# A change to a kernel

A Trainium2 kernel in raw Bass. Each change is traced through the code before it is run; then its result is given, and at the end why.

## The inputs

From the reference program:

~~~python
kernel_name = 'mk_gnn_ffn_d1_gnn_r8_95a2b8'
~~~

The reference program's inputs, by name, type and shape:

~~~text
x: float32 [12500, 256]
src: int32 [200000]
dst: int32 [200000]
edge_weight: float32 [200000]
L0_gnn_eps: float32 [1]
L0_gnn_W1: float32 [256, 256]
L0_gnn_b1: float32 [256]
L0_gnn_g1: float32 [256]
L0_gnn_be1: float32 [256]
L0_gnn_W2: float32 [256, 256]
L0_gnn_b2: float32 [256]
L0_gnn_g2: float32 [256]
L0_gnn_be2: float32 [256]
L0_ffn_W1: float32 [256, 1024]
L0_ffn_b1: float32 [1024]
L0_ffn_Wg: float32 [1024, 8]
L0_ffn_bg: float32 [8]
L0_ffn_Wd: float32 [8, 1024, 256]
L0_ffn_bd: float32 [8, 256]
~~~

## The kernel

This version passes the check below. Parts that the changes do not touch are left out, as marked.

~~~python
from contextlib import ExitStack
import concourse.bass as bass
from concourse import mybir
F32 = mybir.dt.float32
BF16 = mybir.dt.bfloat16
I32 = mybir.dt.int32
ALU = mybir.AluOpType
ACT = mybir.ActivationFunctionType
AX = mybir.AxisListType
P = 128
N = 12500
E = 200000
D = 256
DH = D // P
HID = 1024
KC = HID // P
NE = 8
EPS = 1e-5
CH = 4
CN = CH * P
NCH = -(-N // CN)
NPAD = NCH * CN
LAST = NCH - 1
DUMMY = NPAD
ROWS = NPAD + P
STREAMS = 4
# ... lines 27 to 33 left out
PAIRS = -(-ETILES // (2 * G))
GROUPS = 2 * PAIRS
FULL_BLOCKS = E // (P * P)
# ... lines 37 to 44 stand in the diff
STRAY = NOWHERE + P
REGION_ROWS = STRAY + CN
PAY_X = HID
PAY_GATE = HID + D
PAY_TOKEN = PAY_GATE + NE
# ... lines 50 to 57 stand in the diff
class Steps:
    def __init__(self, eng, sem):
        self.eng, self.sem, self.n = eng, sem, 0
    def restart(self):
        self.eng.sem_clear(self.sem)
        self.n = 0
    def link(self, ins):
        self.n += 1
        ins.then_inc(self.sem, 1)
        self.eng.wait_ge(self.sem, self.n)
# ... lines 68 to 72 left out
    for _ in range(3):
# ... lines 74 to 76 left out
class Memory:
    def __init__(self, nc, ctx, phase):
        self.nc, self.ctx, self.phase = nc, ctx, phase
    def sb(self, name, shape, dt=F32):
        return self.ctx.enter_context(self.nc.sbuf_tensor(f"{self.phase}_{name}", shape, dt))
    def ps(self, name, shape, dt=F32):
        return self.ctx.enter_context(self.nc.psum_tensor(f"{self.phase}_{name}", shape, dt))
    def sem(self, name):
        return self.ctx.enter_context(self.nc.semaphore(f"{self.phase}_{name}"))
def prepare(nc, c, x, src, dst, weight, gnn_eps, table, accs, halves, edge_cols, bases, flag):
    with ExitStack() as ctx:
# ... lines 88 to 91 left out
        stats = m.sb("stats", [P, CH, 6])
# ... lines 93 to 138 left out
        steps_sem = m.sem("steps")
        def chunk(t, i):
            return t[ds(i * CN, CN), :].rearrange("(j p) f -> p j f", p=P)
        def blocks(a):
            return a[0:FULL_BLOCKS * P * P].rearrange("(b q e) -> q b e", q=P, e=P)
        with nc.Block() as block:
            @block.sync
            def _(sp):
# ... lines 147 to 155 left out
                def load(i, s):
                    sp.dma_start(xt[:, s, :, :], chunk(x, i)).then_inc(x_in[s], 16)
# ... lines 158 to 166 left out
                sp.dma_start(xt[:, 0, 0:full, :],
                             x[LAST * CN:LAST * CN + full * P, :].rearrange("(j p) f -> p j f", p=P)).then_inc(x_in[0], 16)
                sp.dma_start(xt[0:part, 0, full, :], x[N - part:N, :]).then_inc(x_in[0], 16)
                sp.wait_ge(zero_set, 1)
                for t in accs[1:]:
                    sp.dma_start(t.rearrange("(p r) f -> p (r f)", p=P).rearrange("p (z w) -> p z w", z=ZRUNS),
                                 zeros[:].unsqueeze(1).to_broadcast([P, ZRUNS, ROWS * D // P // ZRUNS])).then_inc(zero_out, 16)
                for t in (table, accs[0]):
                    sp.dma_start(t[NPAD:ROWS, :], zeros[:, 0:D]).then_inc(zero_out, 16)
# ... lines 176 to 179 left out
                sp.wait_ge(zero_out, 16 * (STREAMS - 1 + 2))
                sp.wait_ge(half_out, 32)
            @block.gpsimd
            def _(pool):
                for t in (nsrc, ndst, nw):
                    pool.memset(t[:, FULL_BLOCKS:EB, :], 0).then_inc(pads_set, 1)
                pool.dma_start(eps_in[:], gnn_eps.partition_broadcast(P)).then_inc(eps_sem, 16)
                pool.memset(zeros[:], 0.0).then_inc(zero_set, 1)
                pool.iota(ramp[:], [[1, P]], base=0, channel_multiplier=-1).then_inc(iotas, 1)
                pool.iota(line[:], [[1, P]], base=0, channel_multiplier=0).then_inc(iotas, 1)
                pool.iota(down[:], [[0, 1]], base=0, channel_multiplier=1).then_inc(iotas, 1)
                pool.iota(rev[:], [[-1, NE]], base=NE, channel_multiplier=0).then_inc(iotas, 1)
            @block.scalar
            def _(act):
                act.wait_ge(consts, 1)
                def turn(i, s, before):
# ... lines 196 to 198 left out
                    act.dma_start(chunk(table, i), xn[:, s]).then_inc(xn_out[s], 16)
                    if not isinstance(i, int) or i >= 2:
                        act.wait_ge(own_out[s], 16 * before)
                    act.activation(own[:, s], xn[:, s], ACT.Identity, scale=eps1[:, 0:1]).then_inc(own_ready, 1)
                    act.wait_ge(own_ready, i + 1)
                    act.dma_start(chunk(accs[0], i), own[:, s]).then_inc(own_out[s], 16)
# ... lines 205 to 210 left out
                for s in range(2):
                    act.wait_ge(xn_out[s], 16 * (LAST // 2 + 1 - s))
                    act.wait_ge(own_out[s], 16 * (LAST // 2 + 1 - s))
            @block.vector
            def _(dve):
# ... lines 216 to 227 left out
                dve.tensor_scalar(eps1[:], eps_in[:], 1.0, None, ALU.add).then_inc(consts, 1)
# ... lines 229 to 236 left out
                dve.sem_inc(half_ready, 1)
                steps.link(dve.tensor_scalar(nhalf[:], nsrc[:], P - 1, None, ALU.bitwise_and))
                steps.link(dve.tensor_copy(nlo[:], nhalf[:]))
                dve.sem_inc(half_ready, 1)
                dve.tensor_copy(nf[:], nsrc[:]).then_inc(flat_ready, 1)
                dve.tensor_copy(ng[:], ndst[:]).then_inc(flat_ready, 1)
                def turn(i, s, before):
                    steps.restart()
                    dve.wait_ge(x_in[s], 16 * (before + 1) if not isinstance(i, int) or i < LAST else 16 * (before + 2))
# ... lines 246 to 251 left out
                    dve.tensor_scalar(var[:], mv[:, s, :, 1:2], EPS, None, ALU.add).then_inc(var_ready, 1)
                    dve.wait_ge(std_ready, i + 1)
                    steps.link(dve.reciprocal(rstd[:], std[:, s]))
                    if not isinstance(i, int) or i >= 2:
                        dve.wait_ge(xn_out[s], 16 * before)
# ... lines 257 to 266 left out
                dve.wait_ge(xn_ready, LAST)
# ... lines 268 to 274 left out
                dve.sem_inc(turned_free, 1)
# ... lines 276 to 294 left out
                dve.tensor_reduce(bad1[:], bad[:].rearrange("p g t -> p (g t)"), AX.X, ALU.add).then_inc(bad_ready, 1)
# ... lines 296 to 299 left out
            def _(pe):
                def turn(to, a):
                    for b in range(EB):
                        last = pe.transpose(to[:, b * P:(b + 1) * P], a[:, b, :], c.ident[:])
                    last.then_inc(turned_ready, 1)
                pe.wait_ge(flat_ready, 2)
                turn(turned, nf)
                turn(turned2, ng)
                pe.wait_ge(turned_free, 1)
                turn(turned, nw)
                pe.wait_ge(turned_free, 2)
                pe.matmul(turned2[:, 0:EGROUPS], c.ones[0:1, :],
                          dcol[0:1, :].rearrange("p (g t) -> p g t", t=G)[:, :, 0],
                          start=True, stop=True).then_inc(turned_ready, 1)
                pe.wait_ge(bad_ready, 1)
                pe.matmul(turned[:, 0:1], c.ones[:, :], bad1[:, :], start=True, stop=True).then_inc(flag_sum, 1)
def add_edges(nc, c, table, accs, halves, edge_cols, bases, flag):
    with ExitStack() as ctx:
# ... lines 318 to 323 left out
        earlier = m.sb("earlier", [P, G, P])
# ... lines 325 to 344 left out
        added = [m.sem(f"added{k}") for k in range(STREAMS)]
# ... lines 346 to 349 left out
        steps_sem = m.sem("steps")
        QUADS = G // 2
        PER = G // STREAMS
        def later(i, by):
            return not isinstance(i, int) or i >= by
# ... lines 355 to 360 left out
        with nc.Block() as block:
            @block.sync
            def _(sp):
                general = sp.value_load(flag[0:1, 0:1], min_val=0, max_val=1)
                def load_rows(i, s):
                    if later(i, 2):
                        sp.wait_ge(rows_done, i - 1)
                    sp.dma_start(rows[:, s, :], halves[:, ds(i * GE, GE)]).then_inc(rows_in[s], 16)
                def group(i, s, fast):
                    load_rows(i, s)
                    if fast:
                        if later(i, 2):
                            sp.wait_ge(sums_done, QUADS * (i - 1))
                            sp.sem_inc(sp_turn, 1)
                        base = sp.value_load(bases[0:1, ds(i, 1)], min_val=0, max_val=N - 1)
                        sp.dma_start(window[:, s, :], table[ds(base, P), :]).then_inc(window_in[s], 16)
# ... lines 377 to 384 left out
            def _(pool):
                general = pool.value_load(flag[0:1, 0:1], min_val=0, max_val=1)
                def gather(i, s):
# ... lines 388 to 390 left out
                    pool.sem_inc(pool_turn, 1)
# ... lines 392 to 396 left out
                def group(i, s, fast):
                    if not fast:
                        gather(i, s)
                    for t in range(G):
# ... lines 401 to 404 left out
                        if later(i, 1) or t >= STREAMS:
                            pool.wait_ge(added[t % STREAMS], 16 * (PER * i + t // STREAMS))
                        pool.sem_inc(pool_turn, 1)
# ... lines 408 to 411 left out
                        ).then_inc(added[t % STREAMS], 16)
# ... lines 413 to 419 left out
            def _(dve):
                general = dve.value_load(flag[0:1, 0:1], min_val=0, max_val=1)
                steps = Steps(dve, steps_sem)
                def group(i, s, fast):
# ... lines 424 to 451 left out
                    dve.sem_inc(target_ready, 1)
# ... lines 453 to 457 left out
            def _(pe):
# ... lines 459 to 511 left out
            def _(act):
                general = act.value_load(flag[0:1, 0:1], min_val=0, max_val=1)
                def group_mix(i, s):
# ... lines 515 to 517 left out
                    act.activation(mix[:, s], ps_mix[:, :, :], ACT.Copy).then_inc(mix_ready, 1)
                def group_sums(i, s):
                    for q in range(QUADS):
# ... lines 521 to 524 left out
                        act.activation(sums[:, s, 2 * q:2 * q + 2, :], ps_sums[:, q, :, :], ACT.Copy).then_inc(sums_ready, 1)
# ... lines 526 to 538 left out
        self.ident = m.sb("ident", [P, P])
        self.before = m.sb("before", [P, P])
        self.after = m.sb("after", [P, P], BF16)
# ... lines 542 to 548 left out
def linear(nc, c, accs, w1, b1, g1, be1, w2, b2, g2, be2, hid, scale, shift):
    with ExitStack() as ctx:
        m = Memory(nc, ctx, "lin")
        parts = m.sb("parts", [P, 2, STREAMS, CH, D])
# ... lines 553 to 559 stand in the diff
        sh1 = m.sb("sh1", [P, DH])
        tmp = m.sb("tmp", [P, DH])
        ps_t = m.ps("ps_t", [P, 2, DH, CN])
        ps_h = m.ps("ps_h", [P, 2, DH, CN])
# ... lines 564 to 570 stand in the diff
        hid_ready = m.sem("hid_ready")
        var_ready = m.sem("var_ready")
        std_ready = m.sem("std_ready")
        norm_ready = m.sem("norm_ready")
        act_turn = m.sem("act_turn")
# ... lines 576 to 583 stand in the diff
            with eng.Fori(1, LAST // 2, 1) as i:
                chunk(2 * i, 0, i)
                chunk(2 * i + 1, 1, i)
            chunk(LAST, 0, LAST // 2)
        def second(i):
            return not isinstance(i, int) or i >= 2
        with nc.Block() as block:
            @block.sync
            def _(sp):
                for a, (w, vs) in enumerate(((w1, (b1, g1, be1)), (w2, (b2, g2, be2)))):
                    sp.dma_start(w_sb[:, a, :, :], w.rearrange("(k p) o -> p k o", p=P)).then_inc(params_in, 16)
                    for b, v in enumerate(vs):
                        for h in range(DH):
                            sp.dma_start(vec[:, a, b, h:h + 1], v[h * P:(h + 1) * P].rearrange("(p o) -> p o", o=1)).then_inc(params_in, 16)
                def chunk(i, s, before):
                    if second(i):
                        sp.wait_ge(turned, i - 1)
                        sp.sem_inc(sp_turn, 1)
                    for k in range(STREAMS):
# ... lines 603 to 634 stand in the diff
                    steps.link(ins)
                    dve.tensor_scalar(tmp[:], mv[:, :, 1], EPS, None, ALU.add).then_inc(var_ready, 1)
                    dve.wait_ge(std_ready, a + 1)
# ... lines 638 to 640 left out
                    steps.link(dve.tensor_tensor(sh[:], vec[:, a, 2, :], tmp[:], ALU.subtract))
                    dve.sem_inc(norm_ready, 1)
                dve.wait_ge(params_in, 16 * 2 * (1 + 3 * DH))
# ... lines 644 to 650 stand in the diff
            def _(pe):
                pe.wait_ge(params_in, 16 * 2 * (1 + 3 * DH))
                def turn(i, s):
                    pe.wait_ge(sum_ready, i + 1)
                    if second(i):
                        pe.wait_ge(hT_ready, i - 1)
                    for h in range(DH):
                        for j in range(CH):
                            ins = pe.transpose(ps_t[:, s, h, j * P:(j + 1) * P], parts[:, s, 0, j, h * P:(h + 1) * P], c.ident[:])
                    ins.then_inc(turned, 1)
                def layer(i, s, a, base):
                    pe.wait_ge(hT_ready, base + i + 1)
                    if base or second(i):
                        pe.wait_ge(hid_ready, DH * (base + i - 1))
# ... lines 665 to 680 left out
                with pe.Fori(0, LAST // 2, 1) as i:
                    layer(2 * i, 1, 1, NCH)
                    layer(2 * i + 1, 0, 1, NCH)
                layer(LAST, 1, 1, NCH)
            @block.scalar
            def _(act):
                act.wait_ge(params_in, 16 * 2 * (1 + 3 * DH))
                def keep_turned(i, s):
                    act.wait_ge(turned, i + 1)
                    if second(i):
                        act.wait_ge(hid_done, DH * (i - 1))
                    act.activation(hT[:, s], ps_t[:, s], ACT.Copy).then_inc(hT_ready, 1)
                def keep_hidden(i, s, a, base):
# ... lines 694 to 706 stand in the diff
                keep_turned(1, 1)
                keep_hidden(0, 0, 0, 0)
                with act.Fori(1, LAST // 2, 1) as i:
# ... lines 710 to 713 left out
                keep_turned(LAST, 0)
                keep_hidden(LAST - 1, 1, 0, 0)
                keep_hidden(LAST, 0, 0, 0)
# ... lines 717 to 720 left out
                with act.Fori(0, LAST // 2, 1) as i:
                    norm(2 * i + 1, 0)
                    keep_hidden(2 * i, 1, 1, NCH)
                    norm(2 * i + 2, 1)
                    keep_hidden(2 * i + 1, 0, 1, NCH)
# ... lines 726 to 732 stand in the diff
        wg_sb = m.sb("wg_sb", [P, KC, NE])
        b_sb = m.sb("b_sb", [P, KC])
        bg_sb = m.sb("bg_sb", [P, NE])
        out2 = m.sb("out2", [P, DH, CN])
        xt = m.sb("xt", [P, CH, D])
        x2 = m.sb("x2", [P, 2, CH, D])
        xn = m.sb("xn", [P, CH, D])
        xnT = m.sb("xnT", [P, 2, DH, CN])
        act_h = m.sb("act_h", [P, KC, CN])
        pay = m.sb("pay", [P, 2, CH, PAY])
        stats = m.sb("stats", [P, CH, 6])
        mv = m.sb("mv", [P, CH, 2])
# ... lines 745 to 750 stand in the diff
        chosen = m.sb("chosen", [P, CH, NE])
        chosen16 = m.sb("chosen16", [P, CH, NE], BF16)
        token = m.sb("token", [P, CH])
# ... lines 754 to 763 left out
        ps_x = m.ps("ps_x", [P, CH, D])
        ps_h = m.ps("ps_h", [P, 2, CN])
# ... lines 766 to 776 stand in the diff
        xn_ready = m.sem("xn_ready")
        xn_turned = m.sem("xn_turned")
# ... lines 779 to 783 left out
        logit_done = m.sem("logit_done")
        chosen_ready = m.sem("chosen_ready")
        place_done = m.sem("place_done")
        where_ready = m.sem("where_ready")
# ... lines 788 to 791 left out
        steps_sem = m.sem("steps")
        PARAMS = 3 + KC
        def all_chunks(eng, chunk):
            chunk(0, 0, 0)
            chunk(1, 1, 0)
            with eng.Fori(1, LAST // 2, 1) as i:
                chunk(2 * i, 0, i)
                chunk(2 * i + 1, 1, i)
            chunk(LAST, 0, LAST // 2)
        def later(i, by=1):
            return not isinstance(i, int) or i >= by
        def is_last(i):
            return isinstance(i, int) and i == LAST
        with nc.Block() as block:
            @block.sync
            def _(sp):
                def load(i):
                    if later(i):
                        sp.wait_ge(moments_ready, i)
                    sp.dma_start(xt[:, 0, :], x[ds(i * CN, P), :]).then_inc(x_in, 16)
                    if is_last(i):
                        part = N - LAST * CN - P
                        sp.dma_start(xt[0:part, 1, :], x[N - part:N, :]).then_inc(x_in, 16)
                    else:
                        sp.dma_start(xt[:, 1:CH, :], x[ds(i * CN + P, CN - P), :].rearrange("(j p) f -> p j f", p=P)).then_inc(x_in, 16)
                load(0)
                sp.dma_start(w_sb[:], w1.rearrange("(k p) o -> p k o", p=P)).then_inc(params_in, 16)
                sp.dma_start(wg_sb[:], wg.rearrange("(k p) o -> p k o", p=P)).then_inc(params_in, 16)
                sp.dma_start(bg_sb[:], bg.partition_broadcast(P)).then_inc(params_in, 16)
# ... lines 821 to 829 stand in the diff
                pool.iota(first_i[:], [[CAP, PAIRS_E], [CAP - 1, 2]], base=0, channel_multiplier=0).then_inc(iotas, 1)
                pool.iota(sign_i[:], [[0, PAIRS_E], [-2, 2]], base=1, channel_multiplier=0).then_inc(iotas, 1)
                def send(i, s):
                    pool.wait_ge(where_ready, i + 1)
                    pool.wait_ge(x2_copied, i + 1)
                    pool.sem_inc(pool_turn, 1)
                    for j in range(CH):
                        pool.indirect_dma_start(
                            out=regions[:, :],
# ... lines 839 to 841 left out
                def chunk(i, s, before):
                    if later(i):
                        send(i - 1, 1 - s)
                    if later(i, 2):
                        pool.wait_ge(sent[s], 16 * CH * before)
                    pool.wait_ge(moments_ready, i + 1)
                    pool.sem_inc(pool_turn, 1)
                    pool.tensor_copy(pay[:, s, :, PAY_X:PAY_X + D], x2[:, s]).then_inc(x2_copied, 1)
                all_chunks(pool, chunk)
                send(LAST, 0)
                for s in range(2):
                    pool.wait_ge(sent[s], 16 * CH * (LAST // 2 + 1 - s))
            @block.scalar
            def _(act):
                act.wait_ge(params_in, 16 * PARAMS)
                def second_output(i):
                    if later(i):
# ... lines 859 to 865 stand in the diff
                    act.wait_ge(xn_turned, i + 1)
                    act.activation(xnT[:, s], ps_x[:].rearrange("p c f -> p (c f)").rearrange("p (k n) -> p k n", k=DH),
                                   ACT.Copy).then_inc(xnT_ready, 1)
                def chunk(i, s, before):
                    if not is_last(i):
                        second_output(i + 1)
                    for k in range(KC):
                        act.wait_ge(h_done, KC * i + k + 1)
# ... lines 874 to 879 stand in the diff
            @block.vector
            def _(dve):
# ... lines 882 to 886 left out
                steps.link(dve.tensor_scalar(stray[:], token[:], float(STRAY), None, ALU.add))
                steps.link(dve.tensor_copy(first[:], first_i[:]))
                wide = [P, CH, NE]
                def residual(i, s):
# ... lines 891 to 901 left out
                    dve.sem_inc(moments_ready, 1)
# ... lines 903 to 910 left out
                def keep_back(i, s, k, before):
                    if k == 0 and later(i, 2):
                        dve.wait_ge(sent[s], 16 * CH * before)
                    dve.wait_ge(back_done, KC * i + k + 1)
                    dve.tensor_copy(pay[:, s, :, k * P:(k + 1) * P], ps_b[:, k % 2, :, :]).then_inc(back_ready, 1)
                def choose(i, s):
                    gates = pay[:, s, :, PAY_GATE:PAY_GATE + NE]
                    dve.wait_ge(logit_done, i + 1)
                    steps.link(dve.tensor_tensor(logit[:], ps_gate, bg_sb[:].unsqueeze(1).to_broadcast(wide), ALU.add))
                    steps.link(dve.tensor_reduce(best[:], logit[:], AX.X, ALU.max))
                    steps.link(dve.tensor_tensor(gates, logit[:], best[:].unsqueeze(2).to_broadcast(wide), ALU.subtract))
                    dve.tensor_copy(pay[:, s, :, PAY_TOKEN], token[:])
                    steps.link(dve.scalar_tensor_tensor(key[:], gates, 0.0, c.rev[:].unsqueeze(1).to_broadcast(wide),
                                                        ALU.is_ge, ALU.mult))
                    steps.link(dve.tensor_reduce(best[:], key[:], AX.X, ALU.max))
                    steps.link(dve.tensor_tensor(chosen[:], key[:], best[:].unsqueeze(2).to_broadcast(wide), ALU.is_equal))
                    if is_last(i):
                        steps.link(dve.tensor_scalar(real[:], token[:], float(N), None, ALU.is_lt))
                        steps.link(dve.tensor_tensor(chosen[:], chosen[:], real[:].unsqueeze(2).to_broadcast(wide), ALU.mult))
                    dve.tensor_tensor(chosen16[:], chosen[:], sign[:].unsqueeze(1).to_broadcast(wide), ALU.mult).then_inc(chosen_ready, 1)
                    steps.link(dve.tensor_scalar(token[:], token[:], float(CN), None, ALU.add))
                def find_places(i, s):
# ... lines 933 to 935 left out
                    if is_last(i):
                        steps.link(dve.tensor_reduce(where[:], place[:], AX.X, ALU.add))
                        steps.link(dve.tensor_scalar(real[:], real[:], -1.0, 1.0, ALU.mult, ALU.add))
                        steps.link(dve.tensor_tensor(real[:], real[:], stray[:], ALU.mult))
                        steps.link(dve.tensor_tensor(where_i[:, s, :], where[:], real[:], ALU.add))
                    else:
                        steps.link(dve.tensor_reduce(where[:], place[:], AX.X, ALU.add))
                        steps.link(dve.tensor_copy(where_i[:, s, :], where[:]))
                    steps.link(dve.tensor_tensor(first[:], first[:], ps_place[:, CH, :], ALU.add))
                    dve.sem_inc(where_ready, 1)
                def chunk(i, s, before):
                    steps.restart()
                    if not is_last(i):
# ... lines 949 to 966 stand in the diff
            def _(pe):
                pe.wait_ge(params_in, 16 * PARAMS)
                def turn_back(i):
                    pe.wait_ge(out2_ready, i + 1)
                    if later(i):
                        pe.wait_ge(xnT_ready, i)
                    for j in range(CH):
                        for k in range(DH):
                            ins = pe.transpose(ps_x[:, j, k * P:(k + 1) * P], out2[:, k, j * P:(j + 1) * P], c.ident[:])
                    ins.then_inc(turned_back, 1)
                def turn_xn(i):
                    pe.wait_ge(xn_ready, i + 1)
                    flat = ps_x[:].rearrange("p c f -> p (c f)")
                    for k in range(DH):
                        for j in range(CH):
                            ins = pe.transpose(flat[:, k * CN + j * P:k * CN + (j + 1) * P], xn[:, j, k * P:(k + 1) * P], c.ident[:])
                    ins.then_inc(xn_turned, 1)
                def back(i, k):
                    pe.wait_ge(h_ready, KC * i + k + 1)
                    if k >= 2 or later(i):
                        pe.wait_ge(back_ready, KC * i + k - 1)
# ... lines 988 to 993 stand in the diff
                        pe.wait_ge(where_ready, i)
                    for j in range(CH + 1):
# ... lines 996 to 1001 left out
                def chunk(i, s, before):
                    for k in range(KC):
                        if k == 0:
                            pe.wait_ge(xnT_ready, i + 1)
                        if k >= 2 or later(i):
                            pe.wait_ge(h_ready, KC * i + k - 1)
                        for q in range(DH):
                            ins = pe.matmul(ps_h[:, k % 2, :], w_sb[:, q, k * P:(k + 1) * P], xnT[:, s, q, :],
                                            start=(q == 0), stop=(q == DH - 1))
# ... lines 1011 to 1039 stand in the diff
        tile_f = m.sb("tile_f", [P, TTILES])
        past = m.sb("past", [P, TTILES])
        row = m.sb("row", [P, TTILES])
# ... lines 1043 to 1056 left out
        hT = m.sb("hT", [P, 2, KC, P])
# ... lines 1058 to 1061 left out
        w_in = m.sem("w_in")
# ... lines 1063 to 1076 left out
        steps_sem = m.sem("steps")
# ... lines 1078 to 1087 left out
        def later(i, by):
            return not isinstance(i, int) or i >= by
        with nc.Block() as block:
            @block.sync
            def _(sp):
                sp.wait_ge(none_set, 1)
                for e in range(NE):
                    end = sp.value_load(ends[0:1, e:e + 1], min_val=0, max_val=NOWHERE - P)
# ... lines 1096 to 1103 stand in the diff
                    if later(i, SLOTS):
                        sp.wait_ge(res_ready, i - SLOTS + 1)
                        sp.sem_inc(sp_turn, 1)
                    at = sp.value_load(row_i[0:1, ds(i, 1)], min_val=0, max_val=NOWHERE)
                    sp.dma_start(pay[:, u % SLOTS, :], regions[ds(at, P), :]).then_inc(pay_in[u % SLOTS], 16)
                all_tiles(sp, tile)
            @block.gpsimd
            def _(pool):
                pool.iota(tile_i[:], [[1, TTILES]], base=0, channel_multiplier=0).then_inc(iotas, 1)
                pool.iota(first[:], [[CAP, PAIRS_E], [CAP - P, 2]], base=0, channel_multiplier=0).then_inc(iotas, 1)
                pool.iota(sign_i[:], [[0, PAIRS_E], [-2, 2]], base=1, channel_multiplier=0).then_inc(iotas, 1)
                def tile(i, u, turn):
                    pool.wait_ge(res_ready, i + 1)
                    pool.sem_inc(pool_turn, 1)
                    pool.indirect_dma_start(
                        out=out[:, :], out_offset=bass.IndirectOffsetOnAxis(ap=token[:, u % 2, :], axis=0),
                        in_=res[:, u % 2, :], in_offset=None, bounds_check=N - 1, oob_is_err=False,
                    ).then_inc(out_done[u % 2], 16)
                all_tiles(pool, tile)
                pool.wait_ge(out_done[0], 16 * ((TTILES + 1) // 2))
                pool.wait_ge(out_done[1], 16 * (TTILES // 2))
            @block.scalar
            def _(act):
                def tile(i, u, turn):
                    s = u % 2
                    act.wait_ge(turned, i + 1)
                    if later(i, 2):
                        act.wait_ge(y_done, i - 1)
                    act.activation(hT[:, s], ps_t[:, s], ACT.Copy).then_inc(hT_ready, 1)
                    if later(i, 2):
                        act.wait_ge(res_ready, i - 1)
                    act.activation(expd[:, s, :], pay[:, u % SLOTS, PAY_GATE:PAY_GATE + NE], ACT.Exp,
                                   accum_out=total[:, s, :]).then_inc(total_ready, 1)
                all_tiles(act, tile)
            @block.vector
            def _(dve):
# ... lines 1140 to 1156 left out
                steps.link(dve.scalar_tensor_tensor(offset[:], offset[:], float(P), first[:], ALU.mult, ALU.add))
                steps.link(dve.memset(expert[:], 0.0))
                for e in range(NE):
                    steps.link(dve.scalar_tensor_tensor(expert[:], tile_f[:], cum[:, e:e + 1], expert[:], ALU.is_ge, ALU.add))
                steps.link(dve.tensor_scalar(row[:], expert[:], float(NE), float(NOWHERE), ALU.is_equal, ALU.mult))
                for e in range(NE):
                    way = float(P) if e % 2 == 0 else float(-P)
                    steps.link(dve.tensor_scalar(past[:], tile_f[:], way, offset[:, e:e + 1], ALU.mult, ALU.add))
                    steps.link(dve.scalar_tensor_tensor(past[:], expert[:], float(e), past[:], ALU.is_equal, ALU.mult))
                    steps.link(dve.tensor_tensor(row[:], row[:], past[:], ALU.add))
# ... lines 1167 to 1173 stand in the diff
                    steps.restart()
                    e = dve.value_load(expert_i[0:1, ds(i, 1)], min_val=0, max_val=NE - 1)
                    dve.wait_ge(y_done, i + 1)
                    if later(i, 2):
                        dve.wait_ge(out_done[s], 16 * (3 * turn + u // 2))
                    dve.sem_inc(dve_turn, 1)
                    steps.link(dve.tensor_tensor(res[:, s, :], ps_y[:, s, 0:D], b_sb[:, ds(e, 1), :].rearrange("p o f -> p (o f)"), ALU.add))
                    dve.tensor_copy(token[:, s, :], pay[:, u % SLOTS, PAY_TOKEN:PAY_TOKEN + 1])
                    dve.wait_ge(total_ready, i + 1)
                    dve.sem_inc(dve_turn, 1)
                    steps.link(dve.reciprocal(prob[:, s, :], total[:, s, :]))
                    dve.scalar_tensor_tensor(res[:, s, :], res[:, s, :], prob[:, s, :],
                                             pay[:, u % SLOTS, PAY_X:PAY_X + D], ALU.mult, ALU.add).then_inc(res_ready, 1)
                all_tiles(dve, tile)
# ... lines 1188 to 1194 stand in the diff
                    if later(i, 2):
                        pe.wait_ge(hT_ready, i - 1)
                    for k in range(KC):
                        ins = pe.transpose(ps_t[:, s, k, :], pay[:, u % SLOTS, k * P:(k + 1) * P], c.ident[:])
                    ins.then_inc(turned, 1)
                def multiply(i, s):
                    e = pe.value_load(expert_i[0:1, ds(i, 1)], min_val=0, max_val=NE - 1)
                    pe.wait_ge(hT_ready, i + 1)
                    if later(i, 2):
                        pe.wait_ge(res_ready, i - 1)
                    for k in range(KC):
# ... lines 1206 to 1220 left out
def gnn_ffn(nc, x, src, dst, edge_weight, gnn_eps, gnn_w1, gnn_b1, gnn_g1, gnn_be1, gnn_w2, gnn_b2, gnn_g2, gnn_be2,
# ... lines 1222 to 1225 left out
    regions = nc.dram_tensor("regions", [REGION_ROWS, PAY], F32).ap()
    with ExitStack() as whole:
        m = Memory(nc, whole, "all")
        c = Constants(m)
        ends = m.sb("ends", [P, NE], I32)
        scale = m.sb("scale", [P, DH])
        shift = m.sb("shift", [P, DH])
        with ExitStack() as ctx:
            e = Memory(nc, ctx, "edges")
            edge_cols = e.sb("cols", [P, EGROUPS, 4, G])
            bases = e.sb("bases", [1, EGROUPS], I32)
            flag = e.sb("flag", [P, 1], I32)
# ... lines 1238 to 1247 stand in the diff
def kernel(**inputs):
    import numpy as _np
    import concourse.bacc as _bacc
# ... lines 1251 to 1257 left out
    args.append(nc.dram_tensor("out_0_dram", [N, D], F32, kind="ExternalOutput").ap())
    gnn_ffn(nc, *args)
    return _run(nc, [arrays], core_ids=[0]).results[0]["out_0_dram"]
~~~

## The check

Each version is built for the chip and then run in the instruction-level simulator with its race detector on. The run must end, and the outputs must be finite and agree with the reference within bounds. A version can fail by a data race, a semaphore race, a deadlock, NaN or inf, wrong values, a read of memory that it has not written, or a refusal by the build. The simulator fills memory that was never written with NaN and refuses most reads of bytes that still belong to an earlier tile.

## Change 1, to the kernel above

~~~diff
--- before.py
+++ after.py
@@ -37,8 +37,6 @@
 REST = E - FULL_BLOCKS * P * P
 REST_ROWS = REST // P
 REST_LAST = REST % P
-BN_COLS = 500
-BN_N = N // BN_COLS
 CAP = -(-(N + 2 * (P - 1)) // 8) * 8
 PAIRS_E = NE // 2
 NOWHERE = PAIRS_E * CAP
@@ -50,8 +48,8 @@
 PAY = PAY_TOKEN + 4
 NO_TOKEN = 1 << 20
 TTILES = N // P + NE
-COUNT_AT = 2
-PLACE_AT = 3
+COUNT_AT = 5
+PLACE_AT = 6
 XN_AT = 6
 def ds(start, size):
     return bass.ds(start, size)
@@ -553,7 +551,7 @@
         hT = m.sb("hT", [P, 2, DH, CN])
         w_sb = m.sb("w_sb", [P, 2, DH, D])
         vec = m.sb("vec", [P, 2, 3, DH])
-        stats = m.sb("stats", [P, DH, BN_N, 6])
+        stats = m.sb("stats", [P, DH, NCH, 6])
         mv = m.sb("mv", [P, DH, 2])
         std = m.sb("std", [P, DH])
         sc1 = m.sb("sc1", [P, DH])
@@ -564,7 +562,6 @@
         params_in = m.sem("params_in")
         parts_in = [m.sem(f"parts_in{s}") for s in range(2)]
         sum_ready = m.sem("sum_ready")
-        half_sum = m.sem("half_sum")
         turned = m.sem("turned")
         hT_ready = m.sem("hT_ready")
         hid_done = m.sem("hid_done")
@@ -576,8 +573,8 @@
         dve_turn = m.sem("dve_turn")
         sp_turn = m.sem("sp_turn")
         steps_sem = m.sem("steps")
-        def columns(i):
-            return hid[:, :, ds(i * CN, CN)]
+        def columns(i, h):
+            return hid[:, ds(i, 1), h, :].rearrange("p o n -> p (o n)")
         def all_chunks(eng, chunk):
             chunk(0, 0, 0)
             chunk(1, 1, 0)
@@ -603,32 +600,27 @@
                         sp.dma_start(parts[:, s, k, :, :],
                                      accs[k][ds(i * CN, CN), :].rearrange("(j p) f -> p j f", p=P)).then_inc(parts_in[s], 16)
                 all_chunks(sp, chunk)
-            @block.gpsimd
-            def _(pool):
-                def chunk(i, s, before):
-                    pool.wait_ge(parts_in[s], 16 * STREAMS * (before + 1))
-                    pool.tensor_tensor(parts[:, s, 2], parts[:, s, 2], parts[:, s, 3], ALU.add).then_inc(half_sum, 1)
-                all_chunks(pool, chunk)
             @block.vector
             def _(dve):
                 steps = Steps(dve, steps_sem)
                 def records(i, base):
                     dve.wait_ge(hid_ready, DH * (base + i + 1))
                     dve.sem_inc(dve_turn, 1)
+                    nodes = N - LAST * CN if isinstance(i, int) and i == LAST else CN
                     for h in range(DH):
-                        ins = dve.bn_stats(stats[:, h, ds(i, 1), :].rearrange("p o r -> p (o r)"), hid[:, h, ds(i * BN_COLS, BN_COLS)])
+                        ins = dve.bn_stats(stats[:, h, ds(i, 1), :].rearrange("p o r -> p (o r)"), columns(i, h)[:, 0:nodes])
                     return ins
                 def chunk1(i, s, before):
                     steps.restart()
                     dve.wait_ge(parts_in[s], 16 * STREAMS * (before + 1))
-                    steps.link(dve.tensor_tensor(parts[:, s, 0], parts[:, s, 0], parts[:, s, 1], ALU.add))
-                    dve.wait_ge(half_sum, i + 1)
-                    ins = dve.tensor_tensor(parts[:, s, 0], parts[:, s, 0], parts[:, s, 2], ALU.add)
-                    ins.then_inc(sum_ready, 1)
-                    if not isinstance(i, int) or i >= 1:
-                        records(i - 1, 0)
+                    for k in range(1, STREAMS - 1):
+                        steps.link(dve.tensor_tensor(parts[:, s, 0], parts[:, s, 0], parts[:, s, k], ALU.add))
+                    dve.tensor_tensor(parts[:, s, 0], parts[:, s, 0], parts[:, s, STREAMS - 1], ALU.add).then_inc(sum_ready, 1)
+                    if second(i):
+                        records(i - 2, 0)
                 def affine(a, sc, sh, base):
                     steps.restart()
+                    records(LAST - 1, base)
                     steps.link(records(LAST, base))
                     for h in range(DH):
                         ins = dve.bn_aggr(mv[:, h, :], stats[:, h, :, :].rearrange("p c r -> p (c r)"))
@@ -644,7 +636,7 @@
                 all_chunks(dve, chunk1)
                 affine(0, sc1, sh1, 0)
                 dve.wait_ge(hid_ready, DH * NCH)
-                with dve.Fori(0, LAST, 1) as i:
+                with dve.Fori(0, LAST - 1, 1) as i:
                     records(i, NCH)
                 affine(1, scale, shift, NCH)
             @block.tensor
@@ -694,13 +686,13 @@
                     for o in range(DH):
                         act.wait_ge(hid_done, DH * (base + i) + o + 1)
                         act.sem_inc(act_turn, 1)
-                        act.activation(hid[:, o, ds(i * CN, CN)], ps_h[:, s, o, :], ACT.Identity,
+                        act.activation(columns(i, o), ps_h[:, s, o, :], ACT.Identity,
                                        bias=vec[:, a, 0, o:o + 1]).then_inc(hid_ready, 1)
                 def norm(i, s):
                     act.wait_ge(hid_done, DH * (NCH + i - 1))
                     act.sem_inc(act_turn, 1)
                     for k in range(DH):
-                        ins = act.activation(hT[:, s, k, :], hid[:, k, ds(i * CN, CN)], ACT.Relu,
+                        ins = act.activation(hT[:, s, k, :], columns(i, k), ACT.Relu,
                                              scale=sc1[:, k:k + 1], bias=sh1[:, k:k + 1])
                     ins.then_inc(hT_ready, 1)
                 keep_turned(0, 0)
@@ -726,7 +718,7 @@
                 keep_hidden(LAST, 1, 1, NCH)
                 act.wait_ge(var_ready, 2)
                 act.activation(std[:], tmp[:], ACT.Sqrt).then_inc(std_ready, 1)
-def gate(nc, c, x, w1, b1, wg, bg, hid, scale, shift, regions, ends):
+def gate(nc, c, x, w1, b1, wg, bg, wd, hid, expert_w, scale, shift, regions, ends):
     with ExitStack() as ctx:
         m = Memory(nc, ctx, "gate")
         w_sb = m.sb("w_sb", [P, DH, HID])
@@ -745,6 +737,7 @@
         rstd = m.sb("rstd", [P, CH, 1])
         var = m.sb("var", [P, CH, 1])
         half = m.sb("half", [P, CH])
+        gT = m.sb("gT", [NE, CN])
         logit = m.sb("logit", [P, CH, NE])
         best = m.sb("best", [P, CH])
         key = m.sb("key", [P, CH, NE])
@@ -766,11 +759,15 @@
         ps_b = m.ps("ps_b", [P, 2, CH, P])
         ps_g = m.ps("ps_g", [P, 512])
         ps_p = m.ps("ps_p", [P, 512])
-        ps_gate = ps_g[:, 0:CH * NE].rearrange("p (j e) -> p j e", e=NE)
+        ps_gate = ps_p[:, 256:256 + CH * NE].rearrange("p (j e) -> p j e", e=NE)
         ps_place = ps_p[:, 0:(CH + 1) * NE].rearrange("p (j e) -> p j e", e=NE)
         params_in = m.sem("params_in")
         iotas = m.sem("iotas")
         x_in = m.sem("x_in")
+        w_in = m.sem("w_in")
+        logit_sum = m.sem("logit_sum")
+        logit_kept = m.sem("logit_kept")
+        pe_turn = m.sem("pe_turn")
         out2_ready = m.sem("out2_ready")
         turned_back = m.sem("turned_back")
         moments_ready = m.sem("moments_ready")
@@ -821,9 +818,17 @@
                 for k in range(KC):
                     sp.dma_start(b_sb[:, k:k + 1], b1[k * P:(k + 1) * P].rearrange("(p o) -> p o", o=1)).then_inc(params_in, 16)
                 load(1)
-                with sp.Fori(2, LAST, 1) as i:
-                    load(i)
+                with sp.Fori(1, LAST // 2 - NE, 1) as i:
+                    load(2 * i)
+                    load(2 * i + 1)
+                with sp.Fori(0, NE, 1) as e:
+                    for u in range(2):
+                        load(LAST - 2 * NE + 2 * e + u)
+                    sp.wait_ge(out2_ready, 2 * e + 2)
+                    sp.dma_start(expert_w[:, ds(e, 1), :, :].rearrange("p o k f -> p (o k) f"),
+                                 wd.rearrange("e (k p) f -> p (e k) f", p=P)[:, ds(e * KC, KC), :]).then_inc(w_in, 16)
                 load(LAST)
+                sp.wait_ge(w_in, 16 * NE)
             @block.gpsimd
             def _(pool):
                 pool.iota(token_i[:], [[P, CH]], base=0, channel_multiplier=1).then_inc(iotas, 1)
@@ -859,7 +864,7 @@
                         act.wait_ge(turned_back, i)
                         act.sem_inc(act_turn, 1)
                     for k in range(DH):
-                        ins = act.activation(out2[:, k, :], hid[:, k, ds(i * CN, CN)], ACT.Relu,
+                        ins = act.activation(out2[:, k, :], hid[:, ds(i, 1), k, :].rearrange("p o n -> p (o n)"), ACT.Relu,
                                              scale=scale[:, k:k + 1], bias=shift[:, k:k + 1])
                     ins.then_inc(out2_ready, 1)
                 def keep_xnT(i, s):
@@ -874,6 +879,10 @@
                         act.activation(act_h[:, k, :], ps_h[:, k % 2, :], ACT.Gelu, bias=b_sb[:, k:k + 1]).then_inc(h_ready, 1)
                         if k == XN_AT and not is_last(i):
                             keep_xnT(i + 1, 1 - s)
+                    act.wait_ge(logit_sum, i + 1)
+                    if later(i):
+                        act.wait_ge(logit_done, i)
+                    act.activation(gT[:], ps_g[0:NE, :], ACT.Copy).then_inc(logit_kept, 1)
                 second_output(0)
                 keep_xnT(0, 0)
                 all_chunks(act, chunk)
@@ -949,18 +958,20 @@
                         residual(i + 1, 1 - s)
                     for k in range(KC):
                         keep_back(i, s, k, before)
-                        if k == 1 and not is_last(i):
+                        if k == 0 and not is_last(i):
                             normalise(i + 1, 1 - s)
+                        if k == 1 and later(i):
+                            choose(i - 1, 1 - s)
                         if k == PLACE_AT and later(i):
                             find_places(i - 1, 1 - s)
-                    choose(i, s)
                 steps.restart()
                 residual(0, 0)
                 normalise(0, 0)
                 dve.wait_ge(params_in, 16 * PARAMS)
                 all_chunks(dve, chunk)
+                steps.restart()
+                choose(LAST, 0)
                 find_places(LAST, 0)
-                steps.restart()
                 steps.link(dve.tensor_scalar(sign[:], sign[:], 0.5 * (P - 1), -0.5 * (P - 1), ALU.mult, ALU.add))
                 steps.link(dve.tensor_tensor(ends[:], first[:], sign[:], ALU.add))
             @block.tensor
@@ -988,6 +999,20 @@
                     for j in range(CH):
                         ins = pe.transpose(ps_b[:, k % 2, j, :], act_h[:, k, j * P:(j + 1) * P], c.ident[:])
                     ins.then_inc(back_done, 1)
+                def add_logits(i, k):
+                    if k == 0 and later(i):
+                        pe.wait_ge(logit_kept, i)
+                    ins = pe.matmul(ps_g[0:NE, :], wg_sb[:, k, :], act_h[:, k, :], start=(k == 0), stop=(k == KC - 1))
+                    if k == KC - 1:
+                        ins.then_inc(logit_sum, 1)
+                def turn_logits(i):
+                    pe.wait_ge(logit_kept, i + 1)
+                    if later(i):
+                        pe.wait_ge(chosen_ready, i)
+                    pe.sem_inc(pe_turn, 1)
+                    for j in range(CH):
+                        ins = pe.transpose(ps_gate[:, j, :], gT[:, j * P:(j + 1) * P], c.ident[0:NE, 0:NE])
+                    ins.then_inc(logit_done, 1)
                 def count(i):
                     pe.wait_ge(chosen_ready, i + 1)
                     if later(i):
@@ -1011,29 +1036,27 @@
                         ins.then_inc(h_done, 1)
                         if k >= 1:
                             back(i, k - 1)
-                        if k == 0 and not is_last(i):
-                            turn_back(i + 1)
+                            add_logits(i, k - 1)
+                        if k == 0:
+                            if not is_last(i):
+                                turn_back(i + 1)
+                            if later(i):
+                                turn_logits(i - 1)
                         if k == COUNT_AT and later(i):
                             count(i - 1)
                         if k == XN_AT and not is_last(i):
                             turn_xn(i + 1)
                     back(i, KC - 1)
-                    if later(i):
-                        pe.wait_ge(chosen_ready, i)
-                    for j in range(CH):
-                        for k in range(KC):
-                            ins = pe.matmul(ps_gate[:, j, :], act_h[:, k, j * P:(j + 1) * P], wg_sb[:, k, :],
-                                            start=(k == 0), stop=(k == KC - 1))
-                    ins.then_inc(logit_done, 1)
+                    add_logits(i, KC - 1)
                 turn_back(0)
                 turn_xn(0)
                 all_chunks(pe, chunk)
+                turn_logits(LAST)
                 count(LAST)
-def experts(nc, c, wd, bd, regions, ends, out):
+def experts(nc, c, w_sb, bd, regions, ends, out):
     SLOTS = 6
     with ExitStack() as ctx:
         m = Memory(nc, ctx, "exp")
-        w_sb = m.sb("w_sb", [P, NE, KC, D])
         b_sb = m.sb("b_sb", [P, NE, D])
         none = m.sb("none", [P, PAY])
         tile_i = m.sb("tile_i", [P, TTILES], I32)
@@ -1096,8 +1119,6 @@
                     sp.dma_start(regions[ds(end, P), :], none[:]).then_inc(none_out, 16)
                 sp.dma_start(regions[NOWHERE:NOWHERE + P, :], none[:]).then_inc(none_out, 16)
                 sp.dma_start(b_sb[:].rearrange("p e f -> p (e f)"), bd.rearrange("e f -> (e f)").partition_broadcast(P)).then_inc(w_in, 16)
-                for e in range(NE):
-                    sp.dma_start(w_sb[:, e, :, :], wd[e].rearrange("(k p) o -> p k o", p=P)).then_inc(w_in, 16)
                 sp.wait_ge(none_out, 16 * (NE + 1))
                 sp.wait_ge(table_ready, 1)
                 def tile(i, u, turn):
@@ -1167,7 +1188,7 @@
                 steps.link(dve.tensor_copy(row_i[:], row[:]))
                 steps.link(dve.tensor_scalar(expert_i[:], expert[:], float(NE - 1), None, ALU.min))
                 dve.sem_inc(table_ready, 1)
-                dve.wait_ge(w_in, 16 * (NE + 1))
+                dve.wait_ge(w_in, 16)
                 dve.sem_inc(dve_turn, 1)
                 def tile(i, u, turn):
                     s = u % 2
@@ -1188,7 +1209,6 @@
             @block.tensor
             def _(pe):
                 pe.wait_ge(table_ready, 1)
-                pe.wait_ge(w_in, 16 * (NE + 1))
                 def turn_tile(i, u, turn):
                     s = u % 2
                     pe.wait_ge(pay_in[u % SLOTS], 16 * (turn + 1))
@@ -1238,10 +1258,12 @@
             prepare(nc, c, x, src, dst, edge_weight, gnn_eps, table, accs, halves, edge_cols, bases, flag)
             add_edges(nc, c, table, accs, halves, edge_cols, bases, flag)
         with ExitStack() as ctx:
-            hid = Memory(nc, ctx, "nodes").sb("hid", [P, DH, NPAD])
+            nodes = Memory(nc, ctx, "nodes").sb("hid", [P, NCH, DH, CN])
+            hid = nodes[:]
+            expert_w = hid.rearrange("p c h n -> p (c h n)")[:, 0:NE * KC * D].rearrange("p (e k f) -> p e k f", e=NE, k=KC)
             linear(nc, c, accs, gnn_w1, gnn_b1, gnn_g1, gnn_be1, gnn_w2, gnn_b2, gnn_g2, gnn_be2, hid, scale, shift)
-            gate(nc, c, x, ffn_w1, ffn_b1, ffn_wg, ffn_bg, hid, scale, shift, regions, ends)
-        experts(nc, c, ffn_wd, ffn_bd, regions, ends, out)
+            gate(nc, c, x, ffn_w1, ffn_b1, ffn_wg, ffn_bg, ffn_wd, hid, expert_w, scale, shift, regions, ends)
+            experts(nc, c, expert_w, ffn_bd, regions, ends, out)
 _INS = ['x', 'src', 'dst', 'edge_weight', 'L0_gnn_eps', 'L0_gnn_W1', 'L0_gnn_b1', 'L0_gnn_g1', 'L0_gnn_be1',
         'L0_gnn_W2', 'L0_gnn_b2', 'L0_gnn_g2', 'L0_gnn_be2', 'L0_ffn_W1', 'L0_ffn_b1', 'L0_ffn_Wg', 'L0_ffn_bg',
         'L0_ffn_Wd', 'L0_ffn_bd']
~~~

### Trace

1. Hunks in order.
 - Constants: BN_COLS and BN_N go; COUNT_AT 2→5, PLACE_AT 3→6.
 - `linear`: `stats` gets NCH records. `half_sum` and the GpSimd block go. `hid` becomes chunk-major [P, NCH, DH, CN]. `records` lags two chunks.
 - `gate`: adds `gT`, `w_in`, `logit_sum`, `logit_kept`, `pe_turn`. `ps_gate` moves into `ps_p` columns 256–287. SP loads `expert_w` over `hid`. Logits are accumulated as [NE, CN] in `ps_g`, then transposed. `choose` is one chunk late.
 - `experts`: weights come from `expert_w`; the call moves inside the `hid` scope.

2. Sizes: NCH = 25, LAST = 24, last chunk 12500 − 24·512 = 212 nodes. `stats` stays at 25 records. `hid` is 25·2·512·4 = 102400 B, the same as before.

3. `linear`, removed GpSimd add: does the DVE now read all four parts safely? Links cover k = 1 and 2. The k = 3 add carries `sum_ready`, PE waits for it, and SP's reload waits `turned`. That chain covers the reads GpSimd used to make, and no remaining line names `half_sum`.

4. `records`: chunk1(2)…chunk1(24) record 0…22, then `affine` records 23 and 24. Pass two loops 0…22, then `affine` again. The wait `DH * (base + i + 1)` follows the ACT writes. The last record takes 212 columns, leaving the padding out. Are unequal counts weighted by `bn_aggr`? The Trainium skill does not say. Each record has six fields per piece, and no printed line shows a wrong weighting.

5. Layout: writer `columns(i, o)`, reader `norm` and gate's `second_output` all use chunk i, half h. Pass-two overwriting of chunk i follows `norm(i)` through `hT_ready`, PE's `layer` and `hid_done`, and pass one's records precede `affine(0)`.

6. `expert_w`: one expert is 8·256 = 2048 floats, exactly chunks 2e and 2e+1 (1024 floats each). SP waits `out2_ready` ≥ 2e+2, which the ACT raises after reading those two chunks: e = 0 waits 2, e = 7 waits 16. The loads run 0, 1, then 2…7, then 8…23, then 24, so none is missed. (e k) merges, since the e stride 262144 equals KC·P·D. `sp.wait_ge(w_in, 16 * NE)` holds the block end until all eight land, which covers the PE wait dropped in `experts`.

7. Space: the large tiles of `gate` are hid 102400, w_sb 8192, out2 4096, xt 4096, x2 8192, xn 4096, xnT 8192, act_h 16384, pay 41344, gT 2048, wg 256: 199296 B against about 212992 B. The rest are small tiles and constants of a few KB, though some lie in omitted lines. `experts` gains 36864 B net, but its visible large tiles (b_sb 8192, none 5168, pay 31008, hT 8192) plus hid leave wide room.

8. Logit operands: lhsT [128, 8], rhs [128, 512], output [8, 512] in one bank, started at k = 0 and stopped at k = 7. No other group uses `ps_g`. The transposes take [8, 128] to [128, 8] with an 8×8 identity. ACT reads PSUM and writes SBUF. These forms are legal.

9. Handshake for `ps_g` and `gT`: add_logits(i, 0) waits `logit_kept` ≥ i; ACT waits `logit_sum` ≥ i+1 and `logit_done` ≥ i; turn_logits(i) waits `logit_kept` ≥ i+1. At i = 1: ACT needs turn_logits(0), issued in PE chunk 1 at k = 0, well before add_logits(1, 7). No cycle arises. `act_h[k]` is rewritten only after the next chunk's `h_done`, later than add_logits in PE order.

10. Does the delayed DVE order deadlock? In chunk i: keep_back 0, normalise(i+1), keep_back 1, choose(i−1), needing `logit_done` i from PE k = 0. PE count(i−1) at k = 5 follows choose. DVE find_places(i−1) at k = 6 follows count. PE back(6) and back(7) need keep_back 4 and 5. GpSimd send(i−1) follows find_places. All advance. `chosen` and `token` are also consumed before the next choose.

11. Shared bank `ps_p`: `ps_place` (columns 0–39) and `ps_gate` (256–287) lie in one 2 KiB bank, on all quadrants. Does anything order turn_logits(i)'s PE write after find_places(i−1)'s DVE reads? The last such read is `first[:], ps_place[:, CH, :]`, after keep_back(i, 6). turn_logits(i) waits `logit_kept` ≥ i+1 and `chosen_ready` ≥ i; the latter is raised in choose(i−1), before find_places(i−1).

12. Indirect waits, i = 5: back(5, 7) waits `back_ready` 8·5+6 = 46, meaning keep_back(5, 5). add_logits(5, 7), then ACT's copy, follow. In chunk 6 at k = 0, turn_back(7) waits `out2_ready` and `xnT_ready`, reached through ACT and normalise(6), a DVE step at k = 0 of chunk 5. None needs find_places(4), which stands after keep_back(5, 6). The first wait reaching past it is back(6, 1), issued later. With PLACE_AT = 3 keep_back(5, 5) would have implied it; at 6 it does not.

13. The tail is tighter: turn_logits(24) follows add_logits(24, 7) and one ACT copy, while find_places(23) may still run. The Trainium skill's PSUM page states that a TensorE write and a VectorE read in one bank and quadrant collide even at disjoint columns, so bank order is required.

14. Reverse direction: count(i−1) waits `chosen_ready` ≥ i, after choose(i−1) has read `ps_gate`; that side is ordered.

15. Weighing: every other new access has a closing line. The unordered pair is find_places(i−1) reading `ps_p` against turn_logits(i) writing it. Bytes are disjoint, and the PE path through an ACT copy is usually slower, so the outcome depends on bank conflicts being judged by order. The forecast is a PSUM bank conflict, with real doubt.

Verdict before the run: it fails with a data race (chance of passing: 47 in 100).

### Result

The version failed with a data race.

~~~text
PsumBankConflict: PSUM bank conflict (core 0): PE WRITE(gate_ps_p) and the earlier DVE READ(gate_ps_p) both use PSUM bank 7, partitions 0-31, and nothing orders them: the earlier instruction is DVE instruction #3621 and engine PE is only synchronized with DVE instructions through #3615.
Prior Instruction I-3221 : DVE TensorTensor wait:S[gate_steps]>=26 out=[dt.float32@gate_first_set:[[8, 128], [1, 8]]] in=[dt.float32@gate_first_set:[[8, 128], [1, 8]], dt.float32@gate_ps_p_set+32:[[512, 128], [1, 8]]] op=AluOpType.add  update:S[gate_steps]++1
Current Instruction I-3829 :  PE Matmult out=[dt.float32@gate_ps_p_set+256:[[512, 128], [1, 8]]] in=[dt.float32@all_ident_set:[[128, 8], [1, 8]], dt.float32@gate_gT_set:[[512, 8], [1, 128]]] start_tensor_calc=True stop_tensor_calc=True is_transpose=True tile_size=(32, 128) tile_position=(0, 0) 
~~~

## Trying a fix

Steps 11, 12 and 15 found it. The message's DVE read at column 32 is `ps_place[:, CH, :]` in `find_places`, instruction 3621; PE is synchronized only through 3615 when the transpose in `turn_logits` writes column 256 of bank 7. `where_ready` at i closes it.

~~~diff
--- before.py
+++ after.py
@@ -1009,5 +1009,5 @@
                     pe.wait_ge(logit_kept, i + 1)
                     if later(i):
-                        pe.wait_ge(chosen_ready, i)
+                        pe.wait_ge(where_ready, i)
                     pe.sem_inc(pe_turn, 1)
                     for j in range(CH):
~~~

`where_ready` reaches i after the linked bank reads of `find_places(i-1)`, which follows `choose(i-1)`; `count(i-1)` has already waited for `chosen_ready` at i, so nothing is lost. No cycle: `find_places(i-1)` needs `count(i-1)` and `back(i, 6)`, both issued before `turn_logits(i)`, the tail included. No space is added. The remaining risk is a later fault, in the tail or in `experts`, that the stop hid. Chance of passing: 85 in 100.

The patched version passed the check.

The pass confirms that `where_ready` at i orders `turn_logits(i)` after the bank reads of `find_places(i-1)`; the patched version was not run on a chip. The patch cures the fault. Dropping the `chosen_ready` wait loses no order, since `count(i-1)` waits for the same count earlier on PE. It gives up overlap between those transposes and `find_places(i-1)`. The tail shares the mended line. The start of `find_places`, lines 933 to 935, is left out, so of its bank reads only the last, `ps_place[:, CH, :]`, is printed.

## Why change 1 failed

The deciding rule is in the Trainium skill's PSUM page: a TensorE write and a VectorE read need ordering per bank and quadrant, even at disjoint columns. A chip that overlapped the two would raise PSUM_COLLISION and could return wrong reads; whether they overlap there is not run. In the passing kernel `ps_gate` lay in `ps_g`, a separate tile, so this pair shared no bank.

The trace in hindsight. Steps 11 to 13 decided it. Step 5 is false in "pass one's records precede `affine(0)`": records 0 to 22 do, while 23 and 24 run inside it, ahead of the aggregation.

Step 15's "usually slower" is a guess with no timing behind it. The result settles step 15's doubt: disjoint bytes did not excuse the pair. The patched version's pass answers step 4's question about unequal record counts, for this check.

To carry over. When a PSUM view moves into a bank that another engine also uses, find a wait or a chain of waits that orders each of its accesses against the other engine's accesses to the same bank and quadrant, in both directions and through whichever view they are made. Trace it again where the change also moves one of those accesses earlier or later.
